# A change to a kernel

A Trainium2 kernel in raw Bass for eight cores. Each change is traced through the code before it is run; then its result is given, and at the end why.

## The inputs

From the reference program:

~~~python
kernel_name = 'mk_decoder_postln_d2_seqx_r8_5637a0'
~~~

The reference program's inputs, by name, type and shape, before any split over the cores:

~~~text
x: float32 [32, 64, 128]
ctx_1024: float32 [32, 64, 128]
mask_BxS2_bf1: bool [32, 64]
L0_attn_Wq: float32 [128, 128]
L0_attn_bq: float32 [128]
L0_attn_Wk: float32 [128, 128]
L0_attn_bk: float32 [128]
L0_attn_Wv: float32 [128, 128]
L0_attn_bv: float32 [128]
L0_xattn_Wq: float32 [128, 128]
L0_xattn_bq: float32 [128]
L0_xattn_Wk: float32 [128, 128]
L0_xattn_bk: float32 [128]
L0_xattn_Wv: float32 [128, 128]
L0_xattn_bv: float32 [128]
L0_xattn_Wo: float32 [128, 128]
L0_xattn_bo: float32 [128]
L0_ffn_Wq: float32 [128, 128]
L0_ffn_bq: float32 [128]
L0_ffn_Wk: float32 [128, 128]
L0_ffn_bk: float32 [128]
L0_ffn_Wv: float32 [128, 128]
L0_ffn_bv: float32 [128]
L0_ffn_Wo: float32 [128, 128]
L0_ffn_bo: float32 [128]
L0_ffn_Wg: float32 [128, 8]
L0_ffn_bg: float32 [8]
L0_ffn_W1: float32 [8, 128, 512]
L0_ffn_b1: float32 [8, 512]
L0_ffn_W2: float32 [8, 512, 128]
L0_ffn_b2: float32 [8, 128]
L1_attn_w_qkv: float32 [128, 384]
L1_attn_b_qkv: float32 [384]
L1_attn_w_out: float32 [128, 128]
L1_attn_b_out: float32 [128]
L1_xattn_Wq: float32 [128, 128]
L1_xattn_bq: float32 [128]
L1_xattn_Wk: float32 [128, 128]
L1_xattn_bk: float32 [128]
L1_xattn_Wv: float32 [128, 128]
L1_xattn_bv: float32 [128]
L1_xattn_Wo: float32 [128, 128]
L1_xattn_bo: float32 [128]
L1_xattn_g0: float32 [128]
L1_xattn_b0: float32 [128]
L1_xattn_g1: float32 [128]
L1_xattn_b1: float32 [128]
L1_ffn_router_w: float32 [8, 128]
L1_ffn_w_gate: float32 [8, 256, 128]
L1_ffn_w_up: float32 [8, 256, 128]
L1_ffn_w_down: float32 [8, 128, 256]
~~~

## The kernel

This version passes the check below. Parts that the changes do not touch are left out, as marked.

~~~python
from contextlib import ExitStack
import concourse.bass as bass
from concourse import mybir
F32 = mybir.dt.float32
F16 = mybir.dt.float16
BF16 = mybir.dt.bfloat16
U8 = mybir.dt.uint8
ALU = mybir.AluOpType
ACT = mybir.ActivationFunctionType
AX = mybir.AxisListType.X
P = 128
D = 128
SEQ = 64
BATCH = 32
CORES = 8
CORE_SEQS = BATCH // CORES
TOKENS = CORE_SEQS * SEQ
TILES = TOKENS // P
PAIR = P // SEQ
HEADS = 16
HD = D // HEADS
GROUPS = 4
GH = HEADS // GROUPS
HALF = HEADS // 2 * SEQ
VW = HD + 1
E = 8
D0 = 512 // P
F1 = 256 // P
INNER = (D0, F1)
BANK = 512
RING = 4
HIDDEN = 6
Y_RING = (2, 4)
BIASES, BIASED = 8, 3
LAG = 4
EPS = 1e-5
MHA_SCALE = float(HD) ** -0.5
ONE_SCALE = float(D) ** -0.5
ROPE_SCALE = 0.125
MASKED = -1e8
ATT = [["0q", "0k", "0v", "row 0v"],
# ... lines 42 to 45 left out
def att_width(name):
    return E if "gate" in name else D
W_OF = {}
W_PARTS = [0]
for part in ATT:
    at = W_PARTS[-1]
# ... lines 52 to 55 left out
W_ATT = W_PARTS[-1]
# ... lines 57 to 61 left out
W_MIX = W_DN1 + E * F1 * D
LOAD, PART = 2048, 512
COLS = ["0q", "0k", "0q partner", "0k partner", "m0k", "m2k", "m0q", "m1q", "m2q", "1q", "1k", "m1k", "m0v", "m1v"]
C_OF = {name: n for n, name in enumerate(COLS)}
C_B1 = len(COLS)
N_COLS = C_B1 + E * D0
K_ID, K_ROPE, K_BLOCK = 0, P, P + SEQ
K_SIGN = K_BLOCK + GH
K_IOTA = K_SIGN + 1
K_ROPE_Q = K_IOTA + E
N_CONST = K_ROPE_Q + SEQ
H_X, H_CONST = 0, TOKENS
H_COLS = H_CONST + N_CONST
N_HEAD = H_COLS + N_COLS
CLOCK = {"start": (5, 0), "x0T": (1, 1), "v0": (2, 2), "o0": (1, 1), "v2ctx": (3, 3), "xT": (1, 1), "m0.o": (0, 0),
         "m1.o": (0, 0), "m2.o": (0, 8), "oT": (2, 0), "m2.oT": (2, 2), "m0.w": (1, 5), "m1.w": (1, 5), "v1": (4, 1), "o1": (1, 1), "w1": (1, 1),
         "zT": (1, 1), "m2.w": (0, 4), "x6T": (1, 1), "y": (6, 4), "s": (0, 3)}
NORMS = [(0, "lb.var"), (0, "lb.a"), (1, "lb.stats"), (1, "lb.var"), (1, "lb.a"), (0, "lb"), (1, "lb"), (0, "l4.var"), (0, "l4.ve"), (1, "l4.ve")]
NORM_CLOCK = 2
class Signal:
    def __init__(self, sem, steps, inc=1):
        self.sem, self.steps, self.inc, self.given = sem, list(steps), inc, 0
        self.value = {x: (n + 1) * inc for n, x in enumerate(self.steps)}
        assert len(self.value) == len(self.steps)
    def after(self, step):
        return self.sem, self.value[step]
    def done(self, step):
        assert self.steps[self.given] == step, (self.steps[self.given], step)
        self.given += 1
        return self.sem, self.inc
def in_quarters(i, hb):
    return i == 1 and hb == 1
def by_head(i, hb):
    return i == 0 and hb == 0
def tensor_steps(i):
    first = ["x0T", "qk0", "v0", "ctxT", "s0", "kctx", "pT0", "o0", "v2ctx"]
    heads = {m: [f"m{m}.xT", f"m{m}.q"] + ["m1.k", "m1.v"] * (m == 1) + ["m2.qt"] * (m == 2) + [f"m{m}.sA", f"m{m}.s", f"m{m}.pT0"]
             + [f"m{m}.pT1a"] * in_quarters(i, 1) + [f"m{m}.pT1", f"m{m}.o", f"m{m}.oT", f"m{m}.w"] for m in range(3)}
    second = ["x2T", "qk1", "v1", "s1", "pT1", "o1", "w1", "zT", "g0", "gT", "gb"]
    return first + heads[0] + second + heads[1] + heads[2] + ["x6T", "g1"]
def scalar_steps(i):
    first = ["x0T", "ctxT", "p0", "k2", "pT0"]
    heads = {m: [f"m{m}.xT", f"m{m}.q"] + ["m1.v"] * (m == 1) + [f"m{m}.p0"] + [f"m{m}.p1a"] * in_quarters(i, 1) + [f"m{m}.p1", f"m{m}.pt0"]
             + [f"m{m}.pt1b"] * in_quarters(i, 1) + [f"m{m}.oT"] for m in range(3)}
    norm = {n: [f"{n}.ln", f"{n}.rstd"] for n in ("l0", "l1", "l2", "l3")}
    second = ["x2T", "q1", "p1", "pT1", "o1", "zT", "z16", "g0", "gT"]
    return (first + norm["l0"] + heads[0] + norm["l1"] + second + norm["l2"] + heads[1] + norm["l3"] + heads[2]
            + ["gelu", "x16", "x6T"])
def vector_steps(i):
    def norm(n, pool=False, affine=False):
        return [f"{n}.stats", f"{n}.var"] + [f"{n}.ve"] * pool + [f"{n}.a"] * affine + [n]
    first = ["q0", "k0", "v0", "nm0", "k0ctx", "vctx", "rec0", "y0"]
    heads = {m: ["m1.kbd"] * (m == 1) + ["m2.qt"] * (m == 2) + [f"m{m}.mx0"] + [f"m{m}.sc0"] * (not by_head(i, 0)) + [f"m{m}.mx1"]
             + ([f"m{m}.sc1a", f"m{m}.sc1", f"m{m}.pt1a"] if in_quarters(i, 1) else [f"m{m}.sc1", f"m{m}.pt1"])
             + [f"m{m}.den", f"m{m}.o"] + ["m2.oq"] * (m == 2) for m in range(3)}
    second = ["k1", "v1", "xb", "nm1", "rec1", "z", "z16", "gnm", "grec", "gates0", "yx", "yb"]
    return (first + norm("l0") + ["v2ctx"] + heads[0] + norm("l1") + second + norm("l2") + heads[1] + norm("l3")
            + heads[2] + norm("la", True, True) + ["m2.shift", "m2.y"] + norm("lb", True, True) + norm("l4", True)
            + ["x16"] + norm("l5", True))
def pool_steps():
    return ["k0", "k2", "la", "lb", "l4", "l5"]
def build(nc, t):
    ctx = ExitStack()
    with ctx:
        def sb(name, shape, dt=F32):
            return ctx.enter_context(nc.sbuf_tensor(name, shape, dt))
        def sem(name):
            return ctx.enter_context(nc.semaphore(name))
# ... lines 130 to 136 left out
        first_row16 = sb("first_row16", [P, SEQ], BF16)
# ... lines 138 to 145 left out
        amask = sb("amask", [P, TILES, P], BF16)
# ... lines 147 to 149 left out
        xT = sb("xT", [P, TILES, P])
# ... lines 151 to 153 left out
        qT = sb("qT", [P, TILES, P])
        kT = sb("kT", [P, TILES, P])
        kbd = [sb(f"kbd{m}", [P, TILES, GH, P]) for m in range(3)]
        vpad = [sb(f"vpad{m}", [P, TILES, PAIR, HEADS // 2, 2, VW]) for m in range(3)]
        v1 = sb("v1", [SEQ, TILES, PAIR, D])
        probs = sb("probs", [P, TILES, 2, HALF])
# ... lines 160 to 164 left out
        qt = sb("qt", [P, TILES, D])
        mx = sb("mx", [P, TILES, 2, HEADS // 2])
        rden = sb("rden", [P, TILES, HEADS])
        sm = sb("sm", [P, TILES, 4])
        stats = sb("stats", [P, TILES, 6])
        mv = sb("mv", [P, TILES, 2])
        ve = sb("ve", [P, TILES, 1])
        rstd = sb("rstd", [P, TILES, 1])
        ge = sb("ge", [P, TILES, E])
        gates = sb("gates", [P, 2, TILES, E])
        gatesT = sb("gatesT", [E, TILES, P])
        gw = sb("gw", [P, 12, TILES, E])
        gm = sb("gm", [P, 8, TILES])
        x16 = sb("x16", [P, 2, 2, TOKENS], F16)
        h32 = sb("h32", [P, HIDDEN, TOKENS])
        h16 = sb("h16", [P, HIDDEN, 2, TOKENS], F16)
        banks = {x: [ctx.enter_context(nc.psum_tensor(f"bank_{x}{i}", [P, BANK], F32)) for i in range(TILES)] for x in "abcx"}
        head_in, ctx_in = sem("head_in"), sem("ctx_in")
        watt_in = [sem(f"watt_in{n}") for n in range(len(W_PARTS) - 1)]
        mask_in, b2_in, stored = sem("mask_in"), sem("b2_in"), sem("stored")
        loads = [0, 2, 1, 3] + list(range(W_GA1 // LOAD, W_MIX // LOAD))
        hi_loads = [n for n in loads if n < W_DN1 // LOAD]
        parts = ([x for e in range(E) for x in (W_UP0 // PART + e, W_DN0 // PART + e)]
                 + [x for c in range((W_UP1 - W_GA1) // PART) for x in (W_GA1 // PART + c, W_UP1 // PART + c)])
        wmix32_in = [sem(f"wmix32_in{n}") for n in loads]
        wmix_hi_in = {n: sem(f"wmix_hi_in{n}") for n in hi_loads}
        filled, rotated, masked, idle_filled = sem("filled"), sem("rotated"), sem("masked"), sem("idle_filled")
        wmix_lo = Signal(sem("wmix_lo"), parts)
        pe_did = [Signal(sem(f"tensor_did{i}"), tensor_steps(i)) for i in range(TILES)]
        act_did = [Signal(sem(f"scalar_did{i}"), scalar_steps(i)) for i in range(TILES)]
        dve_did = [Signal(sem(f"vector_did{i}"), vector_steps(i)) for i in range(TILES)]
        pool_did = [Signal(sem(f"pool_did{i}"), pool_steps()) for i in range(TILES)]
# ... lines 197 to 212 left out
        def h32_after(c):
            return (h32_by_vector if c in h32_by_vector.value else h32_by_scalar).after(c)
        def column(f, n):
            return n if f else n // D0 * D0 + (0, 2, 1, 3)[n % D0]
        def used_after(c):
            f, n = c
            return h_used.after(c) if c in h_used.value else y_full.after((f, n // INNER[f]))
        def lockstep(chain):
            live = [chain(i) for i in range(TILES)]
            while live:
                live = [c for c in live if next(c, "ended") != "ended"]
# ... lines 224 to 226 left out
        def weight(name):
            return watt[:, W_OF[name]:W_OF[name] + att_width(name)]
        def parity(ap, u):
            return ap.rearrange("p (j u i) -> p u j i", u=2, i=HD)[:, u]
        def row(name):
            return weight("row " + name)
        def col(name):
            return cols[:, C_OF[name]:C_OF[name] + 1]
        def at_bank(x, i, a=0, n=P):
            return banks[x][i][:, a:a + n]
        def scores(i, hb):
            return banks["ab"[hb]][i][:].rearrange("p (h k) -> p h k", k=SEQ)
        def attended(i):
            return at_bank("b", i, 0, HEADS * VW).rearrange("p (h w) -> p h w", h=HEADS)
        def up_bank(n):
            return banks["ab"[n % 2]][n % RING // 2]
        def y_bank(f, e):
            n = e % Y_RING[f]
            return banks["x"][n][:, 0:TOKENS] if n < 2 else banks["c"][n - 2][:, TOKENS:2 * TOKENS]
        def by_seq(ap):
            return ap.rearrange("p (s k) -> p s k", s=PAIR)
        def blocks(ap):
            return ap.unsqueeze(1).broadcast_to([P, GH, P])
        block_mask = kc[:, K_BLOCK:K_BLOCK + GH].unsqueeze(2).broadcast_to([P, GH, P])
        @block.sync
        def _(sp):
            sp.dma_start(head[:], t["head"]).then_inc(head_in, 16)
            sp.dma_start(cs[:].rearrange("p t d -> p (t d)"), t["ctx"]).then_inc(ctx_in, 16)
            at = slice(W_PARTS[1], W_PARTS[2])
            sp.dma_start(watt[:, at], t["watt"][:, at]).then_inc(watt_in[1], 16)
# ... lines 257 to 266 left out
        def _(pe):
            mm = nc.tensor.matmul
            def transpose(out, src, n=P):
                return nc.tensor.transpose(out, src, kc[0:n, K_ID:K_ID + n])
            def prod3(out, left, right, first=True, last=True, check=False):
                mm(out, left(0), right(0), start=first, stop=False, skip_group_check=check)
                mm(out, left(0), right(1), start=False, stop=False, skip_group_check=check)
                return mm(out, left(1), right(0), start=False, stop=last, skip_group_check=check)
            def keep_clock(step, i, x="a"):
                for _ in range(CLOCK[step][i]):
                    mm(banks[x][i][:], idle[:, 0:P], idle[:], start=True, stop=True)
            def project(out, name, src):
                return mm(out, weight(name), src, start=True, stop=True)
            def with_bias(out, name):
                mm(out, first_row[:], row(name), start=True, stop=False)
            def project_tokens(out, src, name):
                return mm(out, src, weight(name), start=True, stop=True)
            def values_of(out, name, src):
                for b in range(PAIR):
                    for u in range(2):
                        last = mm(out[64 * u:64 * u + 64, b * 64:(b + 1) * 64], src[:, b * SEQ:(b + 1) * SEQ], parity(weight(name), u),
                                  start=True, stop=True)
                return last
            def single(i, a):
                pe.wait_ge(*act_did[i].after("x2T" if a else "x0T"))
                if a == 0:
                    pe.wait_ge(rotated, 1)
# ... lines 294 to 323 left out
                for b in range(PAIR):
                    at = slice(b * SEQ, (b + 1) * SEQ)
                    if a:
                        last = mm(at_bank("x", i)[:, at], v1[:, i, b], p1T[:, i, at], start=True, stop=True)
                    else:
                        last = mm(at_bank("x", i)[at], p1T[:, i, at], v1[:, i, b], start=True, stop=True)
                last.then_inc(*pe_did[i].done(f"o{a}"))
                keep_clock(f"o{a}", i)
                yield
                if a == 0:
                    pe.wait_ge(*act_did[i].after("k2"))
                    values_of(at_bank("c", i, 2 * P), "m2v", k2T[:, i]).then_inc(*pe_did[i].done("v2ctx"))
                    keep_clock("v2ctx", i)
                else:
                    pe.wait_ge(*act_did[i].after("o1"))
                    project_tokens(at_bank("c", i), oT[:, i], "1o").then_inc(*pe_did[i].done("w1"))
                    keep_clock("w1", i)
                yield
            def mha(i, m, normed):
                pe.wait_ge(*dve_did[i].after(normed))
                transpose(at_bank("x", i), xs[:, i]).then_inc(*pe_did[i].done(f"m{m}.xT"))
                keep_clock("xT", i)
                yield
                pe.wait_ge(*act_did[i].after(f"m{m}.xT"))
                project(at_bank("x", i, P), f"m{m}q", xT[:, i]).then_inc(*pe_did[i].done(f"m{m}.q"))
                if m == 1:
                    project(at_bank("c", i), "m1k", xT[:, i]).then_inc(*pe_did[i].done("m1.k"))
                if m == 2:
                    mm(at_bank("c", i), xT[:, i], weight("m2q"), start=True, stop=True).then_inc(*pe_did[i].done("m2.qt"))
                if m == 0:
                    pe.wait_ge(masked, 4)
                    pe.wait_ge(*dve_did[i].after("vctx"))
                    for hb in range(2):
                        for b in range(PAIR):
                            at = slice(b * SEQ, (b + 1) * SEQ)
                            mm(banks["ab"[hb]][i][at, :], first_row16[:], amask[:, i, at].unsqueeze(1).broadcast_to([P, HEADS // 2, SEQ]),
                               start=True, stop=False, skip_group_check=True)
                yield
                def score(groups, step):
                    for g in groups:
                        rows = slice(32 * g, 32 * g + 32)
                        for b in range(PAIR):
                            at = slice(b * SEQ, (b + 1) * SEQ)
                            last = mm(at_bank("ab"[g // 2], i, g % 2 * 256, 256)[at], qT[rows, i, at], kbd[m][rows, i, :, at],
                                      start=m > 0, stop=m > 0 or g % 2 == 1, skip_group_check=m == 0)
                    last.then_inc(*pe_did[i].done(f"m{m}.{step}"))
                pe.wait_ge(*act_did[i].after(f"m{m}.q"))
                if m == 1:
                    values_of(at_bank("x", i, 3 * P), "m1v", xT[:, i]).then_inc(*pe_did[i].done("m1.v"))
                pe.wait_ge(*(dve_did[i].after("m1.kbd") if m == 1 else pool_did[i].after(f"k{m}")))
                score((0, 2), "sA")
                pe.wait_ge(*pe_did[i].after(f"m{m}.sA"))
                score((1, 3), "s")
                if i:
                    for j in range(TILES):
                        if m == 1:
                            pe.wait_ge(*act_did[j].after("m1.v"))
                        with_bias(at_bank("x", j, 2 * P), f"m{m}o")
                        if m < 2:
                            mm(at_bank("x", j, 2 * P), xT[:, j], kc[:, K_ID:K_ID + P], start=False, stop=False)
                    if m != 1:
                        pe.wait_ge(*dve_did[i].after("m2.qt" if m else "v2ctx"))
                    keep_clock("s", i, "c")
                yield
                def transposed(hb):
                    pe.wait_ge(*act_did[i].after(f"m{m}.p{hb}a" if in_quarters(i, hb) else f"m{m}.p{hb}"))
                    for j in range(4):
                        if in_quarters(i, hb) and j == 2:
                            pe.wait_ge(*act_did[i].after(f"m{m}.p1"))
                        last = transpose(at_bank("c", 0, j * P) if in_quarters(i, hb) and j > 1 else at_bank("ca"[hb], i, j * P),
                                         probs[:, i, hb, j * P:(j + 1) * P])
                        if in_quarters(i, hb) and j == 1:
                            last.then_inc(*pe_did[i].done(f"m{m}.pT1a"))
                    last.then_inc(*pe_did[i].done(f"m{m}.pT{hb}"))
                def attend(hb):
                    if hb == 0:
                        pe.wait_ge(*act_did[i].after(f"m{m}.pt0"))
                    else:
                        pe.wait_ge(*dve_did[i].after(f"m{m}.pt1a" if in_quarters(i, hb) else f"m{m}.pt1"))
                    for j in range(4):
                        if in_quarters(i, hb) and j == 2:
                            pe.wait_ge(*act_did[i].after(f"m{m}.pt1b"))
                        for b in range(PAIR):
                            last = mm(at_bank("b", i, (4 * hb + j) * 2 * VW, 2 * VW)[64 * b:64 * b + 64], pt[:, i, hb, j * P + b * SEQ:j * P + (b + 1) * SEQ],
                                      vpad[m][:, i, b, 4 * hb + j].rearrange("p u w -> p (u w)"), start=True, stop=True)
                    if hb == 1:
                        last.then_inc(*pe_did[i].done(f"m{m}.o"))
                        keep_clock(f"m{m}.o", i)
                transposed(0)
                transposed(1)
                if i == 0:
                    attend(0)
                yield
                if i:
                    attend(0)
                attend(1)
                yield
                pe.wait_ge(*dve_did[i].after("la" if m == 2 else f"m{m}.o"))
                transpose(at_bank("c", i), zs[:, i] if m == 2 else os_[:, i].rearrange("p h d -> p (h d)")).then_inc(*pe_did[i].done(f"m{m}.oT"))
                keep_clock("m2.oT" if m == 2 else "oT", i)
                if m < 2:
                    yield
                pe.wait_ge(*act_did[i].after(f"m{m}.oT"))
                mm(at_bank("x", i, 2 * P), oT[:, i], weight(f"m{m}o"), start=False, stop=True).then_inc(*pe_did[i].done(f"m{m}.w"))
                keep_clock(f"m{m}.w", i)
                yield
            def before_mixture0(i):
# ... lines 431 to 433 left out
                pe.wait_ge(head_in, 16)
                transpose(at_bank("x", i), xs[:, i]).then_inc(*pe_did[i].done("x0T"))
                keep_clock("x0T", i)
                pe.wait_ge(watt_in[0], 16)
                yield
                yield from single(i, 0)
                pe.wait_ge(filled, 3)
                pe.wait_ge(watt_in[2], 16)
                yield from mha(i, 0, "l0")
# ... lines 443 to 452 left out
                with_bias(at_bank("c", i, P, E), "gate")
                mm(at_bank("c", i, P, E), xT[:, i], weight("gate 0"), start=False, stop=True).then_inc(*pe_did[i].done("g0"))
                yield
            def gate_biases(i):
                pe.wait_ge(*dve_did[i].after("gates0"))
                transpose(at_bank("c", i, 3 * P)[0:E], gates[:, 0, i]).then_inc(*pe_did[i].done("gT"))
                yield
            def add_gate_biases(i):
                pe.wait_ge(*act_did[i].after("gT"))
                pe.wait_ge(b2_in, 16)
                mm(at_bank("c", i), gatesT[:, i], b2[:], start=True, stop=True).then_inc(*pe_did[i].done("gb"))
                yield
            def before_mixture1(i):
# ... lines 466 to 468 left out
                if i == 0:
                    for j, step in NORMS:
                        pe.wait_ge(*dve_did[j].after(step))
                        for _ in range(NORM_CLOCK):
                            mm(banks["a"][0][:], idle[:, 0:P], idle[:], start=True, stop=True)
# ... lines 474 to 477 left out
            def gate_scores(i):
                pe.wait_ge(*act_did[i].after("x6T"))
                mm(at_bank("c", i, P, E), xT[:, i], weight("gate 1"), start=True, stop=True).then_inc(*pe_did[i].done("g1"))
                yield
            def mixture(f):
# ... lines 483 to 535 left out
        def _(act):
            go = nc.scalar.activation
            def copied(i, step, dst, src):
                act.wait_ge(*pe_did[i].after(step))
                go(dst, src, ACT.Copy).then_inc(*act_did[i].done(step))
            def norm(i, name):
                act.wait_ge(*dve_did[i].after(f"{name}.var"))
                go(ve[:, i], mv[:, i, 1:2], ACT.Ln, bias=eps[:]).then_inc(*act_did[i].done(f"{name}.ln"))
                act.wait_ge(*act_did[i].after(f"{name}.ln"))
                go(rstd[:, i], ve[:, i], ACT.Exp, scale=-0.5).then_inc(*act_did[i].done(f"{name}.rstd"))
                yield
            def softmax(i, a):
                act.wait_ge(*dve_did[i].after(f"nm{a}"))
                go(p1[:, i], at_bank("x", i, 3 * P, SEQ), ACT.Exp, bias=sm[:, i, 1:2],
                   accum_out=sm[:, i, 2:3]).then_inc(*act_did[i].done(f"p{a}"))
                yield
                if a == 0:
                    act.wait_ge(*pe_did[i].after("kctx"))
                    go(k2T[:, i], at_bank("c", i, P), ACT.Identity, bias=col("m2k")).then_inc(*act_did[i].done("k2"))
                copied(i, f"pT{a}", p1T[:, i], at_bank("a", i, 2 * P)[0:SEQ])
                yield
            def mha(i, m):
                copied(i, f"m{m}.xT", xT[:, i], at_bank("x", i))
                yield
                act.wait_ge(*pe_did[i].after(f"m{m}.q"))
                act.wait_ge(rotated, 3)
                go(qT[:, i], at_bank("x", i, P), ACT.Identity, bias=qcol[:, m:m + 1], scale=MHA_SCALE).then_inc(*act_did[i].done(f"m{m}.q"))
                yield
                if m == 1:
                    act.wait_ge(*pe_did[i].after("m1.v"))
                    for u in range(2):
                        at = slice(64 * u, 64 * u + 64)
                        last = go(vpad[1][at, i, :, :, u, 0:HD], at_bank("x", i, 3 * P)[at].rearrange("p (b j d) -> p b j d", b=PAIR, d=HD), ACT.Copy)
                    last.then_inc(*act_did[i].done("m1.v"))
                    yield
                def exp(hb):
                    if by_head(i, hb):
                        act.wait_ge(*dve_did[i].after(f"m{m}.mx{hb}"))
                        for h in range(HEADS // 2):
                            last = go(probs[:, i, hb, h * SEQ:(h + 1) * SEQ], scores(i, hb)[:, h], ACT.Exp, bias=mx[:, i, hb, h:h + 1])
                    elif in_quarters(i, hb):
                        act.wait_ge(*dve_did[i].after(f"m{m}.sc{hb}a"))
                        go(probs[:, i, hb, 0:256], probs[:, i, hb, 0:256], ACT.Exp).then_inc(*act_did[i].done(f"m{m}.p{hb}a"))
                        act.wait_ge(*dve_did[i].after(f"m{m}.sc{hb}"))
                        last = go(probs[:, i, hb, 256:512], probs[:, i, hb, 256:512], ACT.Exp)
                    else:
                        act.wait_ge(*dve_did[i].after(f"m{m}.sc{hb}"))
                        last = go(probs[:, i, hb], probs[:, i, hb], ACT.Exp)
                    last.then_inc(*act_did[i].done(f"m{m}.p{hb}"))
                exp(0)
                exp(1)
                act.wait_ge(*pe_did[i].after(f"m{m}.pT0"))
                go(pt[:, i, 0], banks["c"][i][:], ACT.Copy).then_inc(*act_did[i].done(f"m{m}.pt0"))
                if in_quarters(i, 1):
                    act.wait_ge(*pe_did[i].after(f"m{m}.pT1"))
                    go(pt[:, i, 1, 256:512], banks["c"][0][:, 256:512], ACT.Copy).then_inc(*act_did[i].done(f"m{m}.pt1b"))
                if m == 2 and i == TILES - 1:
                    nc.scalar.preload_act_table_set("gelu_and_others")
                yield
                if m < 2:
                    act.wait_ge(*pe_did[i].after(f"m{m}.oT"))
                    go(oT[:, i], at_bank("c", i), ACT.Identity, bias=col(f"m{m}v")).then_inc(*act_did[i].done(f"m{m}.oT"))
                    yield
                else:
                    copied(i, f"m{m}.oT", oT[:, i], at_bank("c", i))
            def before_mixture0(i):
# ... lines 602 to 605 left out
                yield from softmax(i, 0)
                act.wait_ge(filled, 3)
                yield from norm(i, "l0")
                yield from mha(i, 0)
# ... lines 610 to 613 left out
                act.wait_ge(rotated, 3)
                go(qT[:, i], at_bank("x", i, P), ACT.Identity, bias=col("1q"), scale=ONE_SCALE).then_inc(*act_did[i].done("q1"))
                yield
                yield from softmax(i, 1)
                copied(i, "o1", oT[:, i], at_bank("x", i))
                yield
                copied(i, "zT", xT[:, i], at_bank("x", i))
                go(x16[:, 0, 0, i * P:(i + 1) * P], at_bank("x", i), ACT.Copy).then_inc(*act_did[i].done("z16"))
                yield
                act.wait_ge(*dve_did[i].after("gnm"))
                go(ge[:, i], at_bank("c", i, P, E), ACT.Exp, bias=sm[:, i, 1:2], accum_out=sm[:, i, 2:3]).then_inc(*act_did[i].done("g0"))
                yield
            def gate_biases(i):
                copied(i, "gT", gatesT[:, i], at_bank("c", i, 3 * P)[0:E])
                yield
            def before_mixture1(i):
# ... lines 630 to 632 left out
                yield from mha(i, 2)
                act.wait_ge(*pe_did[i].after("m2.w"))
                go(ys[:, i], at_bank("x", i, 2 * P), ACT.Gelu).then_inc(*act_did[i].done("gelu"))
                if i == TILES - 1:
                    nc.scalar.preload_act_table_set("silu_and_others")
                yield
                act.wait_ge(*pe_did[i].after("x6T"))
                go(x16[:, 1, 0, i * P:(i + 1) * P], at_bank("x", i), ACT.Copy).then_inc(*act_did[i].done("x16"))
                yield
                act.wait_ge(*dve_did[i].after("x16"))
                copied(i, "x6T", xT[:, i], at_bank("x", i))
                yield
            def mixture0():
                for n in range(E * D0):
# ... lines 647 to 651 left out
                    if c in hi_done.value:
                        go(h16[:, n % HIDDEN, 0], up_bank(n)[:, 0:TOKENS], ACT.Relu, bias=bias).then_inc(*hi_done.done(c))
                    else:
                        go(h32[:, n % HIDDEN], up_bank(n)[:, 0:TOKENS], ACT.Relu, bias=bias).then_inc(*h32_by_scalar.done(c))
                    if n == BIASES:
                        lockstep(gate_biases)
            def mixture1():
                for n in range(E * F1):
                    c = (1, n)
                    act.wait_ge(*up_full.after(c))
                    if n >= HIDDEN:
                        act.wait_ge(*used_after((1, n - HIDDEN)))
                    go(h32[:, n % HIDDEN], up_bank(n)[:, 0:TOKENS], ACT.Silu).then_inc(*silu_done.done(c))
                    if n == 4:
                        act.wait_ge(*gate_link.after(12))
                        go(gw[:, 2:4], gw[:, 0:2], ACT.Tanh, scale=0.5).then_inc(gate_tanh, 1)
            def weights(n):
                at = slice(W_PARTS[n], W_PARTS[n + 1])
                act.dma_start(watt[:, at], t["watt"][:, at]).then_inc(watt_in[n], 16)
# ... lines 671 to 681 left out
        def _(dve):
            v = nc.vector
            tt, stt = v.tensor_tensor, v.scalar_tensor_tensor
            def norm_stats(i, name, src):
                v.bn_stats(stats[:, i], src).then_inc(*dve_did[i].done(f"{name}.stats"))
                dve.wait_ge(*dve_did[i].after(f"{name}.stats"))
                v.bn_aggr(mv[:, i], stats[:, i]).then_inc(*dve_did[i].done(f"{name}.var"))
            def norm(i, name, src, pool=False, gain=None, shift=None, dst=None):
                dst = xs[:, i] if dst is None else dst
                norm_stats(i, name, src)
# ... lines 692 to 697 left out
                yield
                dve.wait_ge(*(pool_did[i].after(name) if pool else act_did[i].after(f"{name}.rstd")))
                if gain is None:
                    last = v.tensor_scalar(dst, src, mv[:, i, 0:1], rstd[:, i], ALU.subtract, ALU.mult)
# ... lines 702 to 705 left out
                yield
            def place_values(i, m, src, step):
                for u in range(2):
                    at = slice(64 * u, 64 * u + 64)
                    last = v.tensor_copy(vpad[m][at, i, :, :, u, 0:HD], src[at].rearrange("p (b j d) -> p b j d", b=PAIR, d=HD))
                last.then_inc(*dve_did[i].done(step))
            def single(i, a):
                dve.wait_ge(*pe_did[i].after(f"qk{a}"))
# ... lines 714 to 725 left out
                dve.wait_ge(*pe_did[i].after(f"s{a}"))
                v.reduce_max(sm[:, i, 1:2], at_bank("x", i, 3 * P, SEQ), AX, negate=True).then_inc(*dve_did[i].done(f"nm{a}"))
                yield
                if a == 0:
# ... lines 730 to 736 left out
            def mask():
                seqs = (lambda ap: ap.rearrange("p t (s k) -> p (t s) k", s=PAIR))
                dve.wait_ge(mask_in, 16)
                v.tensor_copy(kmask[:].rearrange("p t k -> p (t k)"), kmask8[:]).then_inc(masked, 1)
                dve.wait_ge(masked, 1)
                v.reduce_max(seq_any[:], seqs(kmask[:]), AX).then_inc(masked, 1)
                dve.wait_ge(masked, 2)
                tt(seqs(ctx_low[:]), seqs(kmask[:]), seq_any[:].unsqueeze(2).broadcast_to([P, TILES * PAIR, SEQ]), ALU.subtract).then_inc(masked, 1)
                dve.wait_ge(masked, 3)
                v.tensor_scalar(amask[:], ctx_low[:], -MASKED, None, ALU.mult).then_inc(masked, 1)
            def context(i):
                dve.wait_ge(masked, 4)
                dve.wait_ge(*pe_did[i].after("kctx"))
                stt(k0T[:, i], at_bank("b", i, P), col("m0k"), kmask[:, i], ALU.add, ALU.mult).then_inc(*dve_did[i].done("k0ctx"))
                dve.wait_ge(filled, 3)
                place_values(i, 0, at_bank("b", i, 2 * P), "vctx")
                yield
            def mha(i, m):
                if m == 1:
                    dve.wait_ge(*pe_did[i].after("m1.k"))
                    stt(kbd[1][:, i], blocks(at_bank("c", i)), col("m1k"), block_mask, ALU.add, ALU.mult).then_inc(*dve_did[i].done("m1.kbd"))
                if m == 2:
                    dve.wait_ge(*pe_did[i].after("m2.qt"))
                    dve.wait_ge(rotated, 4)
                    tt(qt[:, i], at_bank("c", i), row("m2q"), ALU.add).then_inc(*dve_did[i].done("m2.qt"))
                yield
                def shifted(hb, h0, h1):
                    at = slice(h0, h1)
                    return tt(probs[:, i, hb].rearrange("p (h k) -> p h k", k=SEQ)[:, at], scores(i, hb)[:, at],
                              mx[:, i, hb, at].unsqueeze(2).broadcast_to([P, h1 - h0, SEQ]), ALU.add)
                dve.wait_ge(*pe_did[i].after(f"m{m}.s"))
                for hb in range(2):
                    v.reduce_max(mx[:, i, hb], scores(i, hb), AX, negate=True).then_inc(*dve_did[i].done(f"m{m}.mx{hb}"))
                    if by_head(i, hb):
                        continue
                    dve.wait_ge(*dve_did[i].after(f"m{m}.mx{hb}"))
                    if in_quarters(i, hb):
                        shifted(hb, 0, 4).then_inc(*dve_did[i].done(f"m{m}.sc{hb}a"))
                        shifted(hb, 4, 8).then_inc(*dve_did[i].done(f"m{m}.sc{hb}"))
                    else:
                        shifted(hb, 0, 8).then_inc(*dve_did[i].done(f"m{m}.sc{hb}"))
                yield
                if in_quarters(i, 1):
                    dve.wait_ge(*pe_did[i].after(f"m{m}.pT1a"))
                    v.tensor_copy(pt[:, i, 1, 0:256], at_bank("a", i, 0, 256)).then_inc(*dve_did[i].done(f"m{m}.pt1a"))
                else:
                    dve.wait_ge(*pe_did[i].after(f"m{m}.pT1"))
                    v.tensor_copy(pt[:, i, 1], banks["a"][i][:]).then_inc(*dve_did[i].done(f"m{m}.pt1"))
                yield
                if m == 2 and i:
                    yield
                dve.wait_ge(*pe_did[i].after(f"m{m}.o"))
                v.reciprocal(rden[:, i], attended(i)[:, :, HD]).then_inc(*dve_did[i].done(f"m{m}.den"))
                dve.wait_ge(*dve_did[i].after(f"m{m}.den"))
                tt(os_[:, i], attended(i)[:, :, 0:HD], rden[:, i].unsqueeze(2).broadcast_to([P, HEADS, HD]), ALU.mult).then_inc(*dve_did[i].done(f"m{m}.o"))
                yield
            def residual(i, m, name):
                dve.wait_ge(*pe_did[i].after(f"m{m}.w"))
                yield from norm(i, name, at_bank("x", i, 2 * P))
            def before_mixture0(i):
                yield from single(i, 0)
                dve.wait_ge(*pe_did[i].after("o0"))
                stt(at_bank("x", i, 2 * P), at_bank("x", i), sm[:, i, 3:4], xs[:, i], ALU.mult, ALU.add).then_inc(*dve_did[i].done("y0"))
                dve.wait_ge(*dve_did[i].after("y0"))
                yield from norm(i, "l0", at_bank("x", i, 2 * P))
                dve.wait_ge(*pe_did[i].after("v2ctx"))
                place_values(i, 2, at_bank("c", i, 2 * P), "v2ctx")
                yield from mha(i, 0)
# ... lines 805 to 814 left out
                dve.wait_ge(*pe_did[i].after("g0"))
                v.reduce_max(sm[:, i, 1:2], at_bank("c", i, P, E), AX, negate=True).then_inc(*dve_did[i].done("gnm"))
                yield
            def gates0(i):
                dve.wait_ge(*act_did[i].after("g0"))
                v.reciprocal(sm[:, i, 3:4], sm[:, i, 2:3]).then_inc(*dve_did[i].done("grec"))
                dve.wait_ge(*dve_did[i].after("grec"))
                v.tensor_scalar(gates[:, 0, i], ge[:, i], sm[:, i, 3:4], None, ALU.mult).then_inc(*dve_did[i].done("gates0"))
                yield
            def residuals(i):
                tt(ys[:, i], zs[:, i], xs[:, i], ALU.add).then_inc(*dve_did[i].done("yx"))
                yield
            def add_biases(i):
                dve.wait_ge(*pe_did[i].after("gb"))
                dve.wait_ge(*y_read.after((0, BIASED - 1)))
                tt(ys[:, i], ys[:, i], at_bank("c", i), ALU.add).then_inc(*dve_did[i].done("yb"))
                yield
# ... lines 832 to 849 left out
            def mixture0():
                inner = D0
                for n in range(E * D0 + LAG):
# ... lines 853 to 855 left out
                    if c in h32_by_vector.value:
                        bias = cols[:, C_B1 + column(0, n):C_B1 + column(0, n) + 1]
                        dve.wait_ge(*hi_done.after(c))
                        if n >= HIDDEN:
                            dve.wait_ge(*used_after((0, n - HIDDEN)))
                        v.tensor_scalar(h32[:, n % HIDDEN], up_bank(n)[:, 0:TOKENS], bias, 0.0, ALU.add, ALU.max).then_inc(*h32_by_vector.done(c))
                    if n >= LAG and (n - LAG) % inner == inner - 1:
                        weigh(0, (n - LAG) // inner)
                        if (n - LAG) // inner == BIASED - 1:
                            lockstep(add_biases)
            def gates1():
# ... lines 867 to 870 left out
                def spread(ap):
                    return ap.unsqueeze(2).broadcast_to([P, TILES, E])
                def first_of(vals, top, c, onehot, n):
                    tt(onehot, vals, spread(top), ALU.is_equal).then_inc(*gate_link.done(n))
                    dve.wait_ge(*gate_link.after(n))
                    stt(tmp, onehot, -float(E), iota, ALU.mult, ALU.add).then_inc(*gate_link.done(n + 1))
                    dve.wait_ge(*gate_link.after(n + 1))
                    yield
                    v.tensor_reduce(c, tmp, AX, ALU.min).then_inc(*gate_link.done(n + 2))
                    dve.wait_ge(*gate_link.after(n + 2))
                    tt(onehot, tmp, spread(c), ALU.is_equal).then_inc(*gate_link.done(n + 3))
                    dve.wait_ge(*gate_link.after(n + 3))
                    yield
# ... lines 884 to 888 left out
                v.reduce_max(m1, lg, AX)
                stt(ab, lg, -1.0, lg, ALU.mult, ALU.max).then_inc(*gate_link.done(1))
                dve.wait_ge(*gate_link.after(1))
                yield
                yield from first_of(lg, m1, c1, one1, 2)
                tt(t1, lg, spread(m1), ALU.subtract)
                stt(masked, one1, -1e30, lg, ALU.mult, ALU.add).then_inc(*gate_link.done(6))
                dve.wait_ge(*gate_link.after(6))
                v.reduce_max(m2, masked, AX)
                tt(k1, ab, spread(m1), ALU.max).then_inc(*gate_link.done(7))
                dve.wait_ge(*gate_link.after(7))
                yield
                yield from first_of(masked, m2, c2, one2, 8)
                tt(t2, masked, spread(m2), ALU.subtract)
                tt(k2, ab, spread(m2), ALU.max).then_inc(*gate_link.done(12))
                dve.wait_ge(*gate_link.after(12))
                stt(k1, k1, -0.02, t1, ALU.mult, ALU.is_le)
# ... lines 906 to 919 left out
                yield
                v.reduce_sum(gm[:, 4:6], kept, AX).then_inc(*gate_link.done(17))
                dve.wait_ge(*gate_link.after(17))
                yield
# ... lines 924 to 945 left out
            def before_mixture1(i):
# ... lines 947 to 954 left out
                flat = os_[:, i].rearrange("p h d -> p (h d)")
                dve.wait_ge(*dve_did[i].after("m2.o"))
                tt(flat, flat, qt[:, i], ALU.add).then_inc(*dve_did[i].done("m2.oq"))
                dve.wait_ge(*dve_did[i].after("m2.oq"))
                yield from norm(i, "la", flat, pool=True, gain=row("g0"), shift=row("b0"), dst=zs[:, i])
                if i == 0:
                    yield
                tt(cs[:, i], xs[:, i], row("b1"), ALU.add).then_inc(*dve_did[i].done("m2.shift"))
                dve.wait_ge(*act_did[i].after("gelu"))
                tt(ys[:, i], ys[:, i], zs[:, i], ALU.add).then_inc(*dve_did[i].done("m2.y"))
                dve.wait_ge(*dve_did[i].after("m2.y"))
                yield from norm(i, "lb", ys[:, i], pool=True, gain=row("g1"), shift=cs[:, i], dst=ys[:, i])
                dve.wait_ge(*dve_did[i].after("lb"))
# ... lines 968 to 972 left out
            def leave(i):
                dve.wait_ge(*y_read.after((1, E - 1)))
                yield from norm(i, "l5", ys[:, i], pool=True)
# ... lines 976 to 993 left out
        def _(pool):
            g = nc.gpsimd
            def split(n):
                down = W_DN0 // PART <= n < W_GA1 // PART
                at = slice(n * PART, n * PART + (PART // 2 if down else PART))
                pool.wait_ge(wmix32_in[n * PART // LOAD], 16)
                pool.wait_ge(wmix_hi_in[n * PART // LOAD], 16)
                g.tensor_tensor(wmix[:, 1, at], wmix32[:, at], wmix[:, 0, at], ALU.subtract).then_inc(*wmix_lo.done(n))
            def key_blocks(i, m):
                pool.wait_ge(*(act_did[i].after("k2") if m else dve_did[i].after("k0ctx")))
                g.tensor_tensor(kbd[m][:, i], blocks((k2T if m else k0T)[:, i]), block_mask, ALU.mult).then_inc(*pool_did[i].done(f"k{m}"))
            def power(i, name):
                pool.wait_ge(*dve_did[i].after(f"{name}.ve"))
                g.tensor_tensor(rstd[:, i], ve[:, i], half[:], ALU.pow).then_inc(*pool_did[i].done(name))
            def lo(f, n):
                c = (f, n)
                pool.wait_ge(*hi_done.after(c))
                pool.wait_ge(*h32_after(c))
                g.tensor_tensor(h16[:, n % HIDDEN, 1], h32[:, n % HIDDEN], h16[:, n % HIDDEN, 0], ALU.subtract).then_inc(*lo_done.done(c))
            def load_hi(n):
                into, of = (x[:, n * LOAD:(n + 1) * LOAD].rearrange("p (e k) -> p e k", k=PART) for x in (wmix[:, 0], t["wmix"]))
                half_of = PART // 2 if W_DN0 // LOAD <= n < W_GA1 // LOAD else PART
                pool.dma_start(into[:, :, 0:half_of], of[:, :, 0:half_of]).then_inc(wmix_hi_in[n], 16)
# ... lines 1017 to 1064 left out
    bias = {"0q": f["L0_attn_bq"], "0k": f["L0_attn_bk"], "0v": f["L0_attn_bv"],
            "m1q": bqkv[0:D], "m1k": bqkv[D:2 * D], "m1v": bqkv[2 * D:], "m1o": f["L1_attn_b_out"]}
# ... lines 1067 to 1071 left out
        bias[x] = f[f"L1_xattn_{x}"]
# ... lines 1073 to 1076 left out
    def att(name):
        return np.broadcast_to(bias[name[4:]][None], (P, att_width(name))) if name.startswith("row ") else proj[name]
# ... lines 1079 to 1101 left out
    def by_tile(a):
        return a.reshape(TILES, P, D).transpose(1, 0, 2).reshape(P, TOKENS)
# ... lines 1104 to 1109 left out
def kernel(**inputs):
    import numpy as np
    import concourse.bacc as bacc
    from concourse.bass_utils import run_bass_kernel_spmd
    nc = bacc.Bacc("TRN2", target_bir_lowering=False, num_devices=CORES)
    cores = [{"in_" + name: np.ascontiguousarray(a) for name, a in core.items()} for core in _arrays(inputs)]
    t = {name[3:]: nc.dram_tensor(name, a.shape, mybir.dt.from_np(a.dtype), kind="ExternalInput").ap() for name, a in cores[0].items()}
    t["out"] = nc.dram_tensor("out", (TOKENS, D), F32, kind="ExternalOutput").ap()
    build(nc, t)
    r = run_bass_kernel_spmd(nc, cores, core_ids=list(range(CORES)))
    return np.concatenate([core["out"].reshape(CORE_SEQS, SEQ, D) for core in r.results], axis=0)
~~~

## The check

Each version is built for the chip and then run in the instruction-level simulator with its race detector on. The run must end, and the outputs must be finite and agree with the reference within bounds. A version can fail by a data race, a semaphore race, a deadlock, NaN or inf, wrong values, a read of memory that it has not written, or a refusal by the build. The simulator fills memory that was never written with NaN and refuses most reads of bytes that still belong to an earlier tile. The race detector takes semaphore waits and drains, with what follows from them, as order. Queue order serves between TensorE's matmuls and transposes, except in the row-tile case below; on another engine it does not order a compute instruction's write after an earlier compute instruction's read, whatever the distance. It also counts as data races, when nothing orders them, two engines on one PSUM bank and 32-partition quadrant, reads included; two matmuls from different row tiles of one tiling mode into one bank and quadrant; and two Pool instructions in which different Q7 cores both read or both write the same 16 partitions, the cores being counted from each operand's start partition. A wait on an engine's compute instruction covers its earlier compute instructions. Most reads of SBUF or PSUM bytes last written under another tensor's name are refused, padding included.

## Change 1, to the kernel above

~~~diff
--- before.py
+++ after.py
@@ -73,7 +73,7 @@
 H_X, H_CONST = 0, TOKENS
 H_COLS = H_CONST + N_CONST
 N_HEAD = H_COLS + N_COLS
-CLOCK = {"start": (5, 0), "x0T": (1, 1), "v0": (2, 2), "o0": (1, 1), "v2ctx": (3, 3), "xT": (1, 1), "m0.o": (0, 0),
+CLOCK = {"start": (5, 0), "x0T": (1, 1), "v0": (2, 2), "o0": (1, 1), "xT": (1, 1), "m0.o": (0, 0),
          "m1.o": (0, 0), "m2.o": (0, 8), "oT": (2, 0), "m2.oT": (2, 2), "m0.w": (1, 5), "m1.w": (1, 5), "v1": (4, 1), "o1": (1, 1), "w1": (1, 1),
          "zT": (1, 1), "m2.w": (0, 4), "x6T": (1, 1), "y": (6, 4), "s": (0, 3)}
 NORMS = [(0, "lb.var"), (0, "lb.a"), (1, "lb.stats"), (1, "lb.var"), (1, "lb.a"), (0, "lb"), (1, "lb"), (0, "l4.var"), (0, "l4.ve"), (1, "l4.ve")]
@@ -95,7 +95,7 @@
     return i == 0 and hb == 0
 def tensor_steps(i):
     first = ["x0T", "qk0", "v0", "ctxT", "s0", "kctx", "pT0", "o0", "v2ctx"]
-    heads = {m: [f"m{m}.xT", f"m{m}.q"] + ["m1.k", "m1.v"] * (m == 1) + ["m2.qt"] * (m == 2) + [f"m{m}.sA", f"m{m}.s", f"m{m}.pT0"]
+    heads = {m: [f"m{m}.xT", f"m{m}.q"] + ["m1.k", "m1.v"] * (m == 1) + ["m2.qt"] * (m == 2) + [f"m{m}.sA"] + [f"m{m}.sB"] * by_head(i, 0) + [f"m{m}.s", f"m{m}.pT0"]
              + [f"m{m}.pT1a"] * in_quarters(i, 1) + [f"m{m}.pT1", f"m{m}.o", f"m{m}.oT", f"m{m}.w"] for m in range(3)}
     second = ["x2T", "qk1", "v1", "s1", "pT1", "o1", "w1", "zT", "g0", "gT", "gb"]
     return first + heads[0] + second + heads[1] + heads[2] + ["x6T", "g1"]
@@ -178,7 +178,9 @@
         x16 = sb("x16", [P, 2, 2, TOKENS], F16)
         h32 = sb("h32", [P, HIDDEN, TOKENS])
         h16 = sb("h16", [P, HIDDEN, 2, TOKENS], F16)
-        banks = {x: [ctx.enter_context(nc.psum_tensor(f"bank_{x}{i}", [P, BANK], F32)) for i in range(TILES)] for x in "abcx"}
+        pair = ctx.enter_context(nc.psum_tensor("bank_ac0", [P, 2, BANK], F32))
+        banks = {x: [pair[:, "ac".index(x)] if x in "ac" and i == 0 else ctx.enter_context(nc.psum_tensor(f"bank_{x}{i}", [P, BANK], F32))[:]
+                     for i in range(TILES)] for x in "abcx"}
         head_in, ctx_in = sem("head_in"), sem("ctx_in")
         watt_in = [sem(f"watt_in{n}") for n in range(len(W_PARTS) - 1)]
         mask_in, b2_in, stored = sem("mask_in"), sem("b2_in"), sem("stored")
@@ -236,6 +238,8 @@
             return banks[x][i][:, a:a + n]
         def scores(i, hb):
             return banks["ab"[hb]][i][:].rearrange("p (h k) -> p h k", k=SEQ)
+        def first_scores():
+            return pair[:, :, 0:HALF // 2].rearrange("p two (h k) -> p two h k", k=SEQ)
         def attended(i):
             return at_bank("b", i, 0, HEADS * VW).rearrange("p (h w) -> p h w", h=HEADS)
         def up_bank(n):
@@ -333,16 +337,26 @@
                 if a == 0:
                     pe.wait_ge(*act_did[i].after("k2"))
                     values_of(at_bank("c", i, 2 * P), "m2v", k2T[:, i]).then_inc(*pe_did[i].done("v2ctx"))
-                    keep_clock("v2ctx", i)
+                    pe.wait_ge(filled, 3)
+                    pe.wait_ge(masked, 4)
+                    pe.wait_ge(*dve_did[i].after("vctx"))
+                    for x in "ab":
+                        open_scores(i, x, 4 if by_head(i, 0) and x == "a" else 8)
                 else:
                     pe.wait_ge(*act_did[i].after("o1"))
                     project_tokens(at_bank("c", i), oT[:, i], "1o").then_inc(*pe_did[i].done("w1"))
                     keep_clock("w1", i)
                 yield
+            def open_scores(i, x, heads):
+                for b in range(PAIR):
+                    at = slice(b * SEQ, (b + 1) * SEQ)
+                    mm(at_bank(x, i, 0, heads * SEQ)[at], first_row16[:], amask[:, i, at].unsqueeze(1).broadcast_to([P, heads, SEQ]),
+                       start=True, stop=False, skip_group_check=True)
             def mha(i, m, normed):
                 pe.wait_ge(*dve_did[i].after(normed))
                 transpose(at_bank("x", i), xs[:, i]).then_inc(*pe_did[i].done(f"m{m}.xT"))
-                keep_clock("xT", i)
+                if m:
+                    keep_clock("xT", i)
                 yield
                 pe.wait_ge(*act_did[i].after(f"m{m}.xT"))
                 project(at_bank("x", i, P), f"m{m}q", xT[:, i]).then_inc(*pe_did[i].done(f"m{m}.q"))
@@ -350,31 +364,38 @@
                     project(at_bank("c", i), "m1k", xT[:, i]).then_inc(*pe_did[i].done("m1.k"))
                 if m == 2:
                     mm(at_bank("c", i), xT[:, i], weight("m2q"), start=True, stop=True).then_inc(*pe_did[i].done("m2.qt"))
-                if m == 0:
-                    pe.wait_ge(masked, 4)
-                    pe.wait_ge(*dve_did[i].after("vctx"))
-                    for hb in range(2):
-                        for b in range(PAIR):
-                            at = slice(b * SEQ, (b + 1) * SEQ)
-                            mm(banks["ab"[hb]][i][at, :], first_row16[:], amask[:, i, at].unsqueeze(1).broadcast_to([P, HEADS // 2, SEQ]),
-                               start=True, stop=False, skip_group_check=True)
-                yield
-                def score(groups, step):
-                    for g in groups:
-                        rows = slice(32 * g, 32 * g + 32)
-                        for b in range(PAIR):
-                            at = slice(b * SEQ, (b + 1) * SEQ)
-                            last = mm(at_bank("ab"[g // 2], i, g % 2 * 256, 256)[at], qT[rows, i, at], kbd[m][rows, i, :, at],
-                                      start=m > 0, stop=m > 0 or g % 2 == 1, skip_group_check=m == 0)
-                    last.then_inc(*pe_did[i].done(f"m{m}.{step}"))
+                yield
+                def score(g, x, at_col):
+                    rows = slice(32 * g, 32 * g + 32)
+                    for b in range(PAIR):
+                        at = slice(b * SEQ, (b + 1) * SEQ)
+                        last = mm(at_bank(x, i, at_col, 256)[at], qT[rows, i, at], kbd[m][rows, i, :, at],
+                                  start=m > 0, stop=m > 0 or at_col > 0 or (by_head(i, 0) and g < 2), skip_group_check=m == 0)
+                    return last
                 pe.wait_ge(*act_did[i].after(f"m{m}.q"))
-                if m == 1:
-                    values_of(at_bank("x", i, 3 * P), "m1v", xT[:, i]).then_inc(*pe_did[i].done("m1.v"))
-                pe.wait_ge(*(dve_did[i].after("m1.kbd") if m == 1 else pool_did[i].after(f"k{m}")))
-                score((0, 2), "sA")
-                pe.wait_ge(*pe_did[i].after(f"m{m}.sA"))
-                score((1, 3), "s")
-                if i:
+                if by_head(i, 0):
+                    if m == 1:
+                        values_of(at_bank("x", i, 3 * P), "m1v", xT[:, i]).then_inc(*pe_did[i].done("m1.v"))
+                    if m == 0:
+                        pe.wait_ge(*dve_did[i].after("v2ctx"))
+                        open_scores(i, "c", 4)
+                    if m == 2:
+                        pe.wait_ge(*dve_did[i].after("m2.qt"))
+                    pe.wait_ge(*(dve_did[i].after("m1.kbd") if m == 1 else pool_did[i].after(f"k{m}")))
+                    score(0, "a", 0)
+                    score(1, "c", 0).then_inc(*pe_did[i].done(f"m{m}.sA"))
+                    score(2, "b", 0).then_inc(*pe_did[i].done(f"m{m}.sB"))
+                    if m == 1:
+                        values_of(at_bank("x", 1, 3 * P), "m1v", xT[:, 1]).then_inc(*pe_did[1].done("m1.v"))
+                    pe.wait_ge(*pe_did[i].after(f"m{m}.sB"))
+                    score(3, "b", 256).then_inc(*pe_did[i].done(f"m{m}.s"))
+                else:
+                    pe.wait_ge(*(dve_did[i].after("m1.kbd") if m == 1 else pool_did[i].after(f"k{m}")))
+                    score(0, "a", 0)
+                    score(2, "b", 0).then_inc(*pe_did[i].done(f"m{m}.sA"))
+                    pe.wait_ge(*pe_did[i].after(f"m{m}.sA"))
+                    score(1, "a", 256)
+                    score(3, "b", 256).then_inc(*pe_did[i].done(f"m{m}.s"))
                     for j in range(TILES):
                         if m == 1:
                             pe.wait_ge(*act_did[j].after("m1.v"))
@@ -410,9 +431,13 @@
                         last.then_inc(*pe_did[i].done(f"m{m}.o"))
                         keep_clock(f"m{m}.o", i)
                 transposed(0)
-                transposed(1)
                 if i == 0:
+                    transposed(1)
+                    yield
                     attend(0)
+                else:
+                    yield
+                    transposed(1)
                 yield
                 if i:
                     attend(0)
@@ -572,7 +597,7 @@
                     if by_head(i, hb):
                         act.wait_ge(*dve_did[i].after(f"m{m}.mx{hb}"))
                         for h in range(HEADS // 2):
-                            last = go(probs[:, i, hb, h * SEQ:(h + 1) * SEQ], scores(i, hb)[:, h], ACT.Exp, bias=mx[:, i, hb, h:h + 1])
+                            last = go(probs[:, i, hb, h * SEQ:(h + 1) * SEQ], first_scores()[:, h // 4, h % 4], ACT.Exp, bias=mx[:, i, hb, h:h + 1])
                     elif in_quarters(i, hb):
                         act.wait_ge(*dve_did[i].after(f"m{m}.sc{hb}a"))
                         go(probs[:, i, hb, 0:256], probs[:, i, hb, 0:256], ACT.Exp).then_inc(*act_did[i].done(f"m{m}.p{hb}a"))
@@ -583,7 +608,11 @@
                         last = go(probs[:, i, hb], probs[:, i, hb], ACT.Exp)
                     last.then_inc(*act_did[i].done(f"m{m}.p{hb}"))
                 exp(0)
-                exp(1)
+                if i == 0:
+                    exp(1)
+                yield
+                if i:
+                    exp(1)
                 act.wait_ge(*pe_did[i].after(f"m{m}.pT0"))
                 go(pt[:, i, 0], banks["c"][i][:], ACT.Copy).then_inc(*act_did[i].done(f"m{m}.pt0"))
                 if in_quarters(i, 1):
@@ -764,11 +793,14 @@
                     at = slice(h0, h1)
                     return tt(probs[:, i, hb].rearrange("p (h k) -> p h k", k=SEQ)[:, at], scores(i, hb)[:, at],
                               mx[:, i, hb, at].unsqueeze(2).broadcast_to([P, h1 - h0, SEQ]), ALU.add)
-                dve.wait_ge(*pe_did[i].after(f"m{m}.s"))
                 for hb in range(2):
+                    if by_head(i, hb):
+                        dve.wait_ge(*pe_did[i].after(f"m{m}.sA"))
+                        v.reduce_max(mx[:, i, hb].rearrange("p (two h) -> p two h", two=2), first_scores(), AX,
+                                     negate=True).then_inc(*dve_did[i].done(f"m{m}.mx{hb}"))
+                        continue
+                    dve.wait_ge(*pe_did[i].after(f"m{m}.s"))
                     v.reduce_max(mx[:, i, hb], scores(i, hb), AX, negate=True).then_inc(*dve_did[i].done(f"m{m}.mx{hb}"))
-                    if by_head(i, hb):
-                        continue
                     dve.wait_ge(*dve_did[i].after(f"m{m}.mx{hb}"))
                     if in_quarters(i, hb):
                         shifted(hb, 0, 4).then_inc(*dve_did[i].done(f"m{m}.sc{hb}a"))
~~~

### Trace

1. Hunks in order.
- `CLOCK` loses `"v2ctx"`.
- `tensor_steps` gains `m{m}.sB` for tile 0.
- Banks a0 and c0 become one tensor `pair` [128, 2, 512], and `banks` now holds APs.
- `first_scores()` views columns 0:256 of both halves of `pair`.
- The v2ctx section of `single` waits on `filled`, `masked` and `vctx`, then opens the m0 mask groups in banks a and b.
- `open_scores` becomes a helper, and the `xT` clock is skipped for m0.
- Tile 0 scores use a0, c0, b0, b0, and tile 0's code also issues tile 1's `m1.v` into bank x1. Tile 1 scores keep a1 and b1.
- `transposed`/`attend` and ACT's `exp(1)` are re-spaced by yields.
- ACT reads `first_scores()`, and DVE reduces it after `sA`.

2. Build: space and shapes. `pair` takes two banks, and a1, b0, b1, c1, x0, x1 take six, so eight in all. `HALF // 2` = 8*64/2 = 256, so `first_scores()` is [128, 2, 4, 64]. The reduce output `mx[:, i, hb].rearrange(...)` is [128, 2, 4], which matches. Head h reads `[:, h // 4, h % 4]`: h=0 gives a0 column 0, h=3 gives a0 192, h=7 gives c0 192. Groups 0 and 1 hold heads 0–3 and 4–7, so that is the right placement. No `keep_clock("v2ctx", i)` call remains in the printed lines.

3. Build: does the `Signal` order hold? Tile 0 in m1 gives xT, q, k, v, sA, sB, s, pT0, pT1, which matches the list. Tile 1's `pe_did[1].done("m1.v")` is issued from tile 0's score section. `lockstep` runs tile 1's q/k section before that, so tile 1's next step is indeed `m1.v`, and its own else branch no longer issues one. For tile 1, pT0, then after the yield pT1a and pT1, still match. ACT tile 1 gives p0, p1a, p1, pt0, pt1b, in list order. The asserts hold.

4. Is the mask opened too early? Tile 0 opens a0 after `after("k2")`, and `o0` had already consumed `p1T`, which is ACT's copy out of bank a. Bank b's reads by DVE (`k0ctx`, `vctx`) are covered by the wait on `vctx`. A clock matmul into a0 would destroy the opened sums, which is why the `xT` clock is now `if m:`; the v2ctx clock is gone too. Tile 1's `xT` clocks go to a1, and those are gated the same way. The accumulated columns survive.

5. Bank c0 as a score bank. For m0, `pe.wait_ge(*dve_did[i].after("v2ctx"))` closes DVE's read of c0, and `k2` was waited on earlier. For m1, `m1.kbd` closes the read of `m1.k`. For m2, the wait on `m2.qt` closes that read. The accumulate flags are sound: m0 scores use `start=False` over columns the mask matmul wrote (c0 0:256, a0 0:256, b0 all), while m1 and m2 start afresh.

6. Row tiles. The groups use K=32 rows 0, 32, 64 and 96. Groups 0, 1 and 2 go to a0, c0 and b0, which are three different banks. Group 3 shares b0 with group 2, and `pe.wait_ge(*pe_did[i].after(f"m{m}.sB"))` stands between them. Tile 1 keeps its wait on `sA` before groups 1 and 3. No pair of row tiles collides.

7. DVE's and ACT's new reads. DVE waits on `sA` on group 1's matmul; group 0 is earlier on PE, so it is covered. PE then writes only b0 and x banks while DVE reads a0 and c0. ACT's exps wait on `mx0`. `transposed(0)` into c0 waits on `p0`, which follows `mx0`; `transposed(1)` into a0 waits on `p1`, which follows `p0` on ACT. These orders are closed.

8. The re-spaced tail. PE issues T0(0), T1(0), T0(1), attend0(0), T1(1). Tile 1's quarters j=2,3 go into c0, whose reader is tile 0's `pt0` copy; `attend(0)` of tile 0 waits on `pt0` before that. ACT issues tile 0's p0 and p1, then tile 1's p0, then tile 0's pt0, then tile 1's p1. Nothing here waits on something issued behind it, so no cycle appears.

9. The moved `m1.v` of tile 1: what does it read and write? `values_of(at_bank("x", 1, 3 * P), "m1v", xT[:, 1])` reads `xT[:, 1]`, and PE waited on tile 1's `m1.xT` in its q section, so the input is ready. It writes bank x1, columns 384:512, on partitions 0–63 and 64–127, so on all four quadrants.

10. Who else touches x1 then? In the previous section PE wrote `project(at_bank("x", i, P), "m1q", ...)` into x1 columns 128:256. ACT then runs `go(qT[:, i], at_bank("x", i, P), ACT.Identity, ...)` with i=1, reading x1 on all partitions, and signals `act_did[1]` step `m1.q`. Formerly tile 1's `values_of` stood after `pe.wait_ge(*act_did[i].after(f"m{m}.q"))` with i=1. In the new code that wait for tile 1 comes only in tile 1's section, after tile 0's section has already issued the write.

11. Does another wait imply it? Before the write PE waits on `act_did[0].after("m1.q")`. ACT follows the same lockstep, so tile 0's qT is issued before tile 1's qT; a wait on a compute instruction covers earlier compute instructions of its engine, not later ones. The wait on `dve_did[0].after("m1.kbd")` leads back to PE's `m1.k` of tile 0 and to earlier DVE work, none of which waits on tile 1's qT. The `sB` wait comes after the write and is PE's own. The surrounding `before_mixture1` lines are partly left out, but the waits inside `mha` are all printed and the wait value for tile 0 cannot stand for tile 1's later step.

12. Different columns do not help. The Trainium skill's PSUM page says that a TensorE write and a ScalarE read on one bank and quadrant collide even at disjoint columns, and the check counts that as a data race. In practice the kbd wait and six score matmuls may delay the PE write past ACT's read, but elapsed time is not an order to the detector.

13. Other places: the bias matmuls into x0 and x1 still wait on `act_did[j].after("m1.v")`, and tile 0's own `m1.v` follows tile 0's q wait. They are clean.

14. Weighing: the build and the m0 phase appear sound, and no hang or value fault was found. The first fault met is in m1: PE's tile 1 `m1.v` write to bank x1 is unordered with ACT's tile 1 `qT` read of that bank. The forecast is a data race in the form of a PSUM bank conflict.

Verdict before the run: it fails with a data race (chance of passing: 8 in 100).

### Result

The version failed with a data race.

~~~text
PsumBankConflict: PSUM bank conflict (core 0): PE WRITE(bank_x1) and the earlier Activation READ(bank_x1) both use PSUM bank 7, partitions 0-31, and nothing orders them: the earlier instruction is Activation instruction #101 and engine PE is only synchronized with Activation instructions through #100.
Prior Instruction I-1447 : ACT Activation wait:S[rotated]>=3 out=[dt.float32@qT_set+128:[[256, 128], [1, 128]]] in=[dt.float32@bank_x1_set+128:[[512, 128], [1, 128]], dt.float32@qcol_set+1:[[3, 128], [1, 1]], 0.3535533905932738, 0] func=ActivationFunctionType.Identity  update:S[scalar_did1]++1
Current Instruction I-747 :  PE Matmult out=[dt.float32@bank_x1_set+384:[[512, 64], [1, 64]]] in=[dt.float32@watt_set+2448:[[3992, 128], [16, 8], [1, 8]], dt.float32@xT_set+128:[[256, 128], [1, 64]]] start_tensor_calc=True stop_tensor_calc=True tile_size=(128, 64) tile_position=(0, 0) 
~~~

## Trying a fix

Steps 10 and 11 found it: I-747 is tile 1's `m1.v` write to `bank_x1`, I-1447 is ACT's tile 1 `qT` read, instruction #101; PE's ordering reaches only #100. PE must wait for `act_did[1]` step `m1.q` directly before that write. No other printed write was moved between tiles.

~~~diff
--- before.py
+++ after.py
@@ -387,4 +387,5 @@
                     score(2, "b", 0).then_inc(*pe_did[i].done(f"m{m}.sB"))
                     if m == 1:
+                        pe.wait_ge(*act_did[1].after("m1.q"))
                         values_of(at_bank("x", 1, 3 * P), "m1v", xT[:, 1]).then_inc(*pe_did[1].done("m1.v"))
                     pe.wait_ge(*pe_did[i].after(f"m{m}.sB"))
~~~

The wait covers ACT's read of x1 on all quadrants. It should close no cycle: PE issues tile 1's `m1.q` one section earlier, and ACT issues tile 1's `qT` before it waits for either tile's `m1.v`. No step or count is added. The remaining risk is a fault hidden in the rest of m1, in m2 or in the left-out lines after them; the printed bank orders there appear closed, which makes a pass likely. Chance of passing: 88 in 100.

The patched version passed the check.

The pass confirms that the `m1.q` wait closes the race and brings no deadlock or hidden fault in the check; the patched version was not run on a chip. It cures the fault: the write now follows the read. It gives up any overlap of that write, and of the `score(3, "b", 256)` behind it, with ACT's tile 1 `qT`. The rest of the change is kept, and the printed lines show no other place to mend.

## Why change 1 failed

The rule comes from the stated check: two engines on one PSUM bank and quadrant need an order, and a wait on an engine's compute instruction covers its earlier compute instructions, not its later ones. Before the change, tile 1's values stood behind `pe.wait_ge(*act_did[i].after(f"m{m}.q"))` with i=1, which ordered them after the read.

The Trainium skill's PSUM page says that on silicon such a collision raises an error and the reader mostly gets wrong data. Whether the two accesses would overlap in this schedule was not measured.

The trace in hindsight. The forecast was right, and for the right cause; steps 10 and 11 decided it. One sentence of step 7 is too narrow: "PE then writes only b0 and x banks while DVE reads a0 and c0" holds for tile 0's section, but nothing holds PE there, and tile 1's section goes on to write a1, b1 and c1. None of these is a0 or c0, so the step's conclusion stands. Step 11 noted left-out `before_mixture1` lines without resting on them. The pass of the patched version settles the doubts on banks a0 and c0 for the check only.

To carry over. When a PSUM write for one tile is moved into another tile's code, list every order that the waits at the old place gave it, and check that the waits before the new place still give each one, directly or through a chain. Include readers of other columns of the same bank and quadrant.
